# Front-phase layer-norm scheduling pulled earlier, and filler matmuls on the TensorEngine around the degree computation

A Trainium2 kernel in raw Bass, reviewed for correctness before it was run.

## The reference

~~~python
import numpy as np
import jax
import jax.numpy as jnp
def _softmax(x, axis=-1):
    return jax.nn.softmax(x, axis=axis)
def _gelu(x):
    return jax.nn.gelu(x, approximate=True)
def _silu(x):
    return jax.nn.silu(x)
def _sigmoid(x):
    return jax.nn.sigmoid(x)
def _layernorm(x, axis=-1, eps=1e-05):
    m = jnp.mean(x, axis=axis, keepdims=True)
    v = jnp.var(x, axis=axis, keepdims=True)
    return (x - m) / jnp.sqrt(v + eps)
def _scatter_add(tgt, idx, src, axis=0):
    return tgt.at[idx].add(src)
def _segment_sum(src, seg, n):
    return jax.ops.segment_sum(src, seg, n)
kernel_name = 'mk_adj_preln_d1_adj_r2_3937d6'
def setup_inputs(seed: int=0):
    np.random.seed(seed)
    _w = jnp.asarray
    def _rec_inputs():
        import jax
        import jax.numpy as jnp
        _gk = jax.random.key(seed)
        x = 7.22e-05 + 1 * jax.random.normal(jax.random.fold_in(_gk, 1), (8, 2048, 128), jnp.float32)
        _a = jax.random.bernoulli(jax.random.fold_in(_gk, 2), 0.000976562, (2048, 2048))
        _a = jnp.logical_or(_a, jnp.swapaxes(_a, -1, -2))
        _a = jnp.logical_or(_a, jnp.eye(2048, dtype=bool))
        _af = _a.astype(jnp.float32)
        _af = _af * jax.random.uniform(jax.random.fold_in(_gk, 3), (2048, 2048), jnp.float32, 0.05, 0.119748)
        adj = _af
        return (x, adj)
    x, adj = _rec_inputs()
    def _L0_gnn_setup():
        import jax, jax.numpy as jnp
        import numpy as np
        B, N, F_IN, F_OUT = (8, 2048, 128, 128)
        key = jax.random.key(seed)
        k1, k2, k3 = jax.random.split(key, 3)
        H = jax.random.normal(k1, (B, N, F_IN), dtype=jnp.float32)
        W = jax.random.normal(k2, (F_IN, F_OUT), dtype=jnp.float32) * (1.0 / np.sqrt(F_IN))
        A = jax.random.normal(k3, (N, N), dtype=jnp.float32) * (1.414 * np.sqrt(2.0 / (N + N)))
        return {'H': H, 'W': W, 'A': A}
    _L0_gnn_all = _L0_gnn_setup()
    _L0_gnn_in = {k: v for k, v in _L0_gnn_all.items() if k in ('W',)}
    del _L0_gnn_all
    return {'x': x, 'adj': adj, 'L0_gnn_W': _L0_gnn_in['W']}
def reference(x, adj, L0_gnn_W):
    import jax
    import jax.numpy as jnp
    def _L0_gnn_ref(H, W, A):
        import jax, jax.numpy as jnp
        import numpy as np
        B, N, F_IN, F_OUT = (8, 2048, 128, 128)
        HW = jnp.einsum('bnf,fo->bno', H, W)
        A_norm = jax.nn.relu((A + A.T) * 0.5)
        D = jnp.sum(A_norm, axis=1)
        D_safe = jnp.where(D > 0, D, 1.0)
        d_inv_sqrt = jnp.where(D > 0, D_safe ** (-0.5), 0.0)
        DAD = d_inv_sqrt[:, None] * A_norm * d_inv_sqrt[None, :]
        L_norm = jnp.eye(N, dtype=H.dtype) - DAD
        out = jnp.einsum('nm,bmo->bno', L_norm, HW)
        return jax.nn.relu(out)
    h = jnp.maximum(_layernorm(x, axis=-1), 0.0)
    x = x + _L0_gnn_ref(h, L0_gnn_W, adj)
    return x
_drawn_inputs = setup_inputs
def setup_inputs(seed=0):
    import zlib
    import numpy as np
    out = dict(_drawn_inputs(seed))
    spreads = {}
    factors = {}
    for name, (base, spread) in spreads.items():
        noise = np.random.default_rng([zlib.crc32(name.encode()), seed]).standard_normal(out[name].shape)
        drawn = base * np.exp(spread * noise) if base else spread * noise
        out[name] = jnp.asarray(drawn.astype(out[name].dtype))
    for name, factor in factors.items():
        out[name] = (out[name] * factor).astype(out[name].dtype)
    return out
~~~

## The kernel before

This version passed the check below.

~~~python
from contextlib import ExitStack
import concourse.bass as bass
from concourse import mybir
from concourse.alu_op_type import AluOpType as ALU
F32 = mybir.dt.float32
F16 = mybir.dt.float16
U32 = mybir.dt.uint32
ACT = mybir.ActivationFunctionType
AX_X = mybir.AxisListType.X
P = 128
GRP = 4
WIDE = GRP * P
EPS = 1e-5
H_SCALE = 2.0 ** 10
W_SCALE = 2.0 ** 10
G_SCALE = 2.0 ** -18
DVE_MIRRORS = (1, 3)
LN_BATCH = 2
LN_SLOTS = 4
LN_OPS = 7
SPARES = 2
LEAD = 6
PAIR = 2
W_AT = (3, 5)
ACCS = 6
XN = 2
SUMS = 3
def gnn_layer(nc, x, adj, w, out):
    B, N, F = x.shape
    T = N // P
    G = T // GRP
    QUARTERS = B // PAIR
    UNITS = T // PAIR
    STAGES = QUARTERS * G
    TILES = STAGES * PAIR
    STEPS = G * T
    assert (QUARTERS, F, w.shape[1]) == (4, P, P)
    steps = [(0, 0), (0, 1), (1, 1), (0, 2), (1, 2), (0, 3), (1, 3), (2, 3), (2, 2), (3, 3)]
    pairs = [s for s, (i, j) in enumerate(steps) if i < j]
    done = {p: min(p + 1, len(steps) - 1) for p in pairs}
    mirrors_at = {s: [p for p in pairs if done[p] == s] for s in range(len(steps))}
    FRONT = len(steps)
    x_step = [0, 0, 1, 2, 9, 9, 9, 9]
    stat_slot = [-9,-9,-8,-7,-1, -1, 0, 0]
    h_slot = [-7, -6, -5, -5, 0, 2, 4, 6]
    h_slot += [16 + 6 * k for k in range(UNITS)] + [68 + 6 * k for k in range(2 * UNITS)]
    stat_slot += [h_slot[UNITS + k - k % LN_BATCH] - 8 + k % LN_BATCH for k in range(3 * UNITS)]
    h_at, stat_at = {}, {}
    for u in range(QUARTERS * UNITS):
        h_at.setdefault(h_slot[u], []).append(u)
        stat_at.setdefault(stat_slot[u], []).append(u)
    assert [u for slot in sorted(h_at) for u in h_at[slot]] == list(range(QUARTERS * UNITS))
    assert [u for slot in sorted(stat_at) for u in stat_at[slot]] == list(range(QUARTERS * UNITS))
    x_v = x.rearrange("(h b) (u i p) f -> h u i p b f", b=PAIR, i=PAIR, p=P)
    x_rows = x.rearrange("b (g i p) f -> b g p i f", i=GRP, p=P)
    out_rows = out.rearrange("b (g i p) f -> b g p i f", i=GRP, p=P)
    adj_v = adj.rearrange("(i k p) m -> i p k m", k=GRP, p=P)
    with ExitStack() as ctx:
        def sb(name, shape, dt=F32):
            return ctx.enter_context(nc.sbuf_tensor(name, shape, dt))
        def sem(name):
            return ctx.enter_context(nc.semaphore(name))
        S = sb("S", [P, T, N])
        L16 = S[:].bitcast(F16)
        hbuf = sb("hbuf", [P, QUARTERS * UNITS, 2, WIDE], F16)
        spare = sb("spare", [P, SPARES, WIDE], F16)
        xn = sb("xn", [P, XN, WIDE])
        g16 = sb("g16", [P, 2, 2, WIDE], F16)
        res = sb("res", [P, 2, WIDE])
        sums = sb("sums", [P, SUMS, WIDE])
        dsv = sb("dsv", [P, 2, WIDE])
        ident = sb("ident", [P, P])
        w16 = sb("w16", [P, 2, P], F16)
        svec = sb("svec", [P, P])
        stats = sb("stats", [P, 2, GRP, 6])
        mv = sb("mv", [P, LN_SLOTS, GRP, 2])
        lnt = sb("lnt", [P, 2, 4, LN_BATCH * GRP])
        mhalf = sb("mhalf", [P, LN_BATCH * GRP])
        dsafe = sb("dsafe", [P, T])
        dpos = sb("dpos", [P, T])
        dneg = sb("dneg", [P, T])
        dminus = sb("dminus", [P, T])
        gmax = sb("gmax", [P, 4])
        ones, w_abs, w_raw, w_inv = (res[:, 0, i * P:(i + 1) * P] for i in range(4))
        w_sum, w_sb = (res[:, 1, i * P:(i + 1) * P] for i in range(2))
        deg = xn[:, 0, 0:4 * T].rearrange("p (i t) -> p i t", i=4)
        deg_part = xn[:, 1, 0:T * G].rearrange("p (t c) -> p t c", t=T)
        ps = ctx.enter_context(nc.psum_tensor("ps", [P, 8, WIDE], F32))
        def x_buf(u, b0=0, b1=GRP):
            home = hbuf[:, u + 2 * UNITS if u < 2 * UNITS else u].rearrange("p c w -> p (c w)").bitcast(F32)
            return home[:, b0 * P:b1 * P]
        def xn_buf(u, b0=0, b1=GRP):
            return x_buf(u, b0, b1) if u < 2 * UNITS else xn[:, u % XN, b0 * P:b1 * P]
        def l_hi(t):
            if t < SPARES:
                return spare[:, t, :]
            g, mt = (t - SPARES) // T, (t - SPARES) % T
            return L16[:, mt, (2 * g + 1) * WIDE:(2 * g + 2) * WIDE]
        def l_lo(t):
            return L16[:, t % T, 2 * (t // T) * WIDE:(2 * (t // T) + 1) * WIDE]
        def s_piece(t):
            return S[:, t % T, (t // T) * WIDE:(t // T + 1) * WIDE]
        adj_in = [[sem(f"adj_in{i}_{j}") for j in range(G)] for i in range(G)]
        w_in = sem("w_in")
        x_in = [sem(f"x_in{u}") for u in range(2 * UNITS)]
        x2_in = [sem(f"x2_in{s}") for s in range(4)]
        sums_in = [sem(f"sums_in{s}") for s in range(SUMS)]
        out_done = [sem(f"out_done{s}") for s in range(SUMS)]
        ident_zero = sem("ident_zero")
        ident_ready = sem("ident_ready")
        w_chain = sem("w_chain")
        w_summed = sem("w_summed")
        a_turned = sem("a_turned")
        a_added = sem("a_added")
        s_ready = sem("s_ready")
        m_turned = sem("m_turned")
        m_taken_act = sem("m_taken_act")
        m_taken_dve = sem("m_taken_dve")
        deg_chain = sem("deg_chain")
        deg_safe = sem("deg_safe")
        deg_root = sem("deg_root")
        max_ready = sem("max_ready")
        max_turned = sem("max_turned")
        d_ready = sem("d_ready")
        stats_raw = sem("stats_raw")
        stats_ready = sem("stats_ready")
        ln_chain = sem("ln_chain")
        xn_ready = sem("xn_ready")
        h_hi_ready = sem("h_hi_ready")
        h_lo_ready = sem("h_lo_ready")
        s_diag = sem("s_diag")
        l_hi_ready = sem("l_hi_ready")
        l_lo_ready = sem("l_lo_ready")
        acc_done = sem("acc_done")
        g_hi_ready = sem("g_hi_ready")
        g_lo_ready = sem("g_lo_ready")
        prod_done = sem("prod_done")
        prod_taken = sem("prod_taken")
        dsv_ready = sem("dsv_ready")
        sum_ready = sem("sum_ready")
        def wait_x(eng, u):
            if u < 2 * UNITS:
                eng.wait_ge(x_in[u], 16 * PAIR)
            else:
                eng.wait_ge(x2_in[u % 4], 16 * PAIR * ((u - 2 * UNITS) // 4 + 1))
        block = ctx.enter_context(nc.Block())
        @block.sync
        def _(sp):
            def load_x(u):
                done = x_in[u] if u < 2 * UNITS else x2_in[u % 4]
                for i in range(PAIR):
                    sp.dma_start(x_buf(u, PAIR * i, PAIR * (i + 1)).rearrange("p (b f) -> p b f", b=PAIR),
                                 x_v[u // UNITS, u % UNITS, i]).then_inc(done, 16)
            def load_sums(e):
                s, b = e // PAIR, e % PAIR
                sp.dma_start(sums[:, e % SUMS, :].rearrange("p (i f) -> p i f", i=GRP),
                             x_rows[PAIR * (s // G) + b, s % G]).then_inc(sums_in[e % SUMS], 16)
            def store_sums(e):
                s, b = e // PAIR, e % PAIR
                sp.wait_ge(sum_ready, e + 1)
                sp.dma_start(out_rows[PAIR * (s // G) + b, s % G],
                             sums[:, e % SUMS, :].rearrange("p (i f) -> p i f", i=GRP)).then_inc(out_done[e % SUMS], 16)
            def load_adj(i, j):
                sp.dma_start(S[:, GRP * i:GRP * (i + 1), j * WIDE:(j + 1) * WIDE],
                             adj_v[i][:, :, j * WIDE:(j + 1) * WIDE]).then_inc(adj_in[i][j], 16)
            sp.dma_start(w_raw, w).then_inc(w_in, 16)
            for s, (i, j) in enumerate(steps):
                load_adj(i, j)
                if i < j:
                    load_adj(j, i)
                for u in range(UNITS):
                    if x_step[u] == s:
                        load_x(u)
            for u in range(UNITS, 2 * UNITS):
                load_x(u)
            for e in range(SUMS):
                load_sums(e)
            def reload_x(k):
                sp.wait_ge(h_hi_ready, k + 1)
                sp.wait_ge(h_lo_ready, k + 1)
                if k >= 4:
                    sp.wait_ge(x2_in[k % 4], 16 * PAIR * (k // 4))
                load_x(2 * UNITS + k)
            for k in range(UNITS):
                reload_x(k)
            for e in range(TILES):
                for k in range(UNITS, 2 * UNITS):
                    if h_slot[k] // T == e / PAIR:
                        reload_x(k)
                store_sums(e)
                if e + SUMS < TILES:
                    sp.wait_ge(out_done[e % SUMS], 16 * (e // SUMS + 1))
                    load_sums(e + SUMS)
            for s in range(SUMS):
                sp.wait_ge(out_done[s], 16 * ((TILES - 1 - s) // SUMS + 1))
        @block.gpsimd
        def _(pool):
            nc.gpsimd.memset(ident[:], 0.0).then_inc(ident_zero, 1)
            nc.gpsimd.memset(mhalf[:], -0.5).then_inc(ident_zero, 1)
            pool.wait_ge(ident_zero, 2)
            nc.gpsimd.affine_select(out=ident[:], in_=ident[:], compare_op=ALU.not_equal, fill=1.0, base=0,
                                    pattern=[[-1, P]], channel_multiplier=1).then_inc(ident_ready, 1)
            def normalise(first):
                k = first // LN_BATCH
                slot = first % LN_SLOTS
                neg_mean, v, y, t = (lnt[:, k % 2, i, :] for i in range(4))
                mean, var = (mv[:, slot:slot + LN_BATCH, :, i].rearrange("p u b -> p (u b)") for i in range(2))
                at = LN_OPS * k
                pool.wait_ge(stats_ready, first + LN_BATCH)
                nc.gpsimd.tensor_scalar(v, var, 1.0, EPS, ALU.mult, ALU.add).then_inc(ln_chain, 1)
                nc.gpsimd.tensor_scalar(neg_mean, mean, -1.0, 0.0, ALU.mult, ALU.add).then_inc(ln_chain, 1)
                pool.wait_ge(ln_chain, at + 1)
                nc.gpsimd.tensor_tensor(y, v, mhalf[:], ALU.pow).then_inc(ln_chain, 1)
                pool.wait_ge(ln_chain, at + 3)
                nc.gpsimd.tensor_tensor(t, v, y, ALU.mult).then_inc(ln_chain, 1)
                pool.wait_ge(ln_chain, at + 4)
                nc.gpsimd.tensor_tensor(t, t, y, ALU.mult).then_inc(ln_chain, 1)
                pool.wait_ge(ln_chain, at + 5)
                nc.gpsimd.tensor_scalar(t, t, -0.5 * H_SCALE, 1.5 * H_SCALE, ALU.mult, ALU.add).then_inc(ln_chain, 1)
                pool.wait_ge(ln_chain, at + 6)
                nc.gpsimd.tensor_tensor(y, y, t, ALU.mult).then_inc(ln_chain, 1)
                pool.wait_ge(ln_chain, at + 7)
                for u in range(first, first + LN_BATCH):
                    if u >= 2 * UNITS + XN:
                        pool.wait_ge(h_lo_ready, u - XN + 1)
                    for b in range(GRP):
                        c = (u - first) * GRP + b
                        last = nc.gpsimd.tensor_scalar(xn_buf(u, b, b + 1), x_buf(u, b, b + 1), neg_mean[:, c:c + 1],
                                                       y[:, c:c + 1], ALU.add, ALU.mult)
                    last.then_inc(xn_ready, 1)
            def scale_rows(s):
                if s >= 2:
                    pool.wait_ge(prod_taken, PAIR * (s - 1))
                g = s % G
                nc.gpsimd.tensor_tensor(
                    dsv[:, s % 2, :].rearrange("p (i f) -> p i f", i=GRP),
                    svec[:].unsqueeze(1).to_broadcast([P, GRP, P]),
                    dpos[:, GRP * g:GRP * (g + 1)].unsqueeze(2).to_broadcast([P, GRP, P]),
                    ALU.mult).then_inc(dsv_ready, 1)
            def add_x(e):
                pool.wait_ge(prod_taken, e + 1)
                pool.wait_ge(sums_in[e % SUMS], 16 * (e // SUMS + 1))
                nc.gpsimd.tensor_tensor(sums[:, e % SUMS, :], res[:, e % 2, :], sums[:, e % SUMS, :],
                                        ALU.add).then_inc(sum_ready, 1)
            for u in range(0, UNITS, LN_BATCH):
                normalise(u)
            pool.wait_ge(d_ready, 2)
            for s in range(2):
                scale_rows(s)
            for tau in range(T * STAGES):
                for u in stat_at.get(tau - 1, []):
                    if u > UNITS and u % LN_BATCH == LN_BATCH - 1:
                        normalise(u - LN_BATCH + 1)
                s = tau // T
                if s and tau % T in W_AT:
                    add_x(PAIR * (s - 1) + W_AT.index(tau % T))
                    if tau % T == W_AT[-1] and s + 1 < STAGES:
                        scale_rows(s + 1)
            for b in range(PAIR):
                add_x(TILES - PAIR + b)
        @block.scalar
        def _(act):
            act.wait_ge(ident_ready, 1)
            nc.scalar.activation(gmax[:, 3:4], ident[:, 0:1], ACT.Sqrt)
            def relu_s(s, k):
                i, j = steps[s]
                n = GRP * j + k
                act.wait_ge(a_added, GRP * s + k + 1)
                piece = S[:, n, i * WIDE:(i + 1) * WIDE]
                nc.scalar.activation(piece, piece, ACT.Relu, accum_out=deg_part[:, n, i:i + 1]).then_inc(s_ready, 1)
            def take_mirror(s, k):
                i, j = steps[s]
                r = GRP * i + k
                act.wait_ge(m_turned, GRP * pairs.index(s) + k + 1)
                nc.scalar.activation(S[:, r, j * WIDE:(j + 1) * WIDE], ps[:, 4 + k, :], ACT.Copy,
                                     accum_out=deg_part[:, r, j:j + 1]).then_inc(m_taken_act, 1)
            def split_h_hi(u):
                act.wait_ge(xn_ready, u + 1)
                nc.scalar.activation(hbuf[:, u, 0, :], xn_buf(u), ACT.Relu).then_inc(h_hi_ready, 1)
            def split_l_hi(t):
                if t >= SPARES:
                    act.wait_ge(l_lo_ready, t - SPARES + 1)
                g, mt = t // T, t % T
                if mt // GRP == g:
                    act.wait_ge(s_diag, mt + 1)
                nc.scalar.activation(l_hi(t), s_piece(t), ACT.Copy, scale=dneg[:, mt:mt + 1]).then_inc(l_hi_ready, 1)
            def split_g_hi(e):
                act.wait_ge(acc_done, e + 1)
                if e >= 2:
                    act.wait_ge(prod_done, e - 1)
                nc.scalar.activation(g16[:, e % 2, 0, :], ps[:, e % ACCS, :], ACT.Copy,
                                     scale=G_SCALE).then_inc(g_hi_ready, 1)
            for s in range(len(steps)):
                for k in range(GRP):
                    relu_s(s, k)
                    for p in mirrors_at[s]:
                        if k not in DVE_MIRRORS:
                            take_mirror(p, k)
                for u in h_at.get(s - FRONT, []):
                    split_h_hi(u)
            act.wait_ge(deg_safe, 1)
            nc.scalar.activation(deg[:, 1, :], dsafe[:], ACT.Sqrt).then_inc(deg_root, 1)
            act.wait_ge(d_ready, 1)
            for t in range(LEAD):
                split_l_hi(t)
            for tau in range(T * STAGES):
                s = tau // T
                if s and tau % T < PAIR:
                    split_g_hi(PAIR * (s - 1) + tau % T)
                if tau + LEAD < STEPS:
                    split_l_hi(tau + LEAD)
                for u in h_at.get(tau, []):
                    split_h_hi(u)
            for b in range(PAIR):
                split_g_hi(TILES - PAIR + b)
        @block.vector
        def _(dve):
            def statistics(u):
                wait_x(dve, u)
                if u >= LN_SLOTS:
                    dve.wait_ge(xn_ready, u - LN_SLOTS + 1)
                for b in range(GRP):
                    nc.vector.bn_stats(stats[:, u % 2, b, :], x_buf(u, b, b + 1)).then_inc(stats_raw, 1)
                for b in range(GRP):
                    dve.wait_ge(stats_raw, GRP * u + b + 1)
                    last = nc.vector.bn_aggr(mv[:, u % LN_SLOTS, b, :], stats[:, u % 2, b, :])
                last.then_inc(stats_ready, 1)
            def split_h_lo(u):
                dve.wait_ge(h_hi_ready, u + 1)
                nc.vector.scalar_tensor_tensor(hbuf[:, u, 1, :], xn_buf(u), 0.0, hbuf[:, u, 0, :], ALU.max,
                                               ALU.subtract).then_inc(h_lo_ready, 1)
            def add_transposed(s, k):
                i, j = steps[s]
                dve.wait_ge(a_turned, GRP * s + (k + 1 if i < j else GRP))
                piece = S[:, GRP * j + k, i * WIDE:(i + 1) * WIDE]
                nc.vector.tensor_tensor(piece, ps[:, k, :], piece, ALU.add).then_inc(a_added, 1)
            def take_mirror(s, k):
                i, j = steps[s]
                r = GRP * i + k
                dve.wait_ge(m_turned, GRP * pairs.index(s) + k + 1)
                nc.vector.tensor_scalar(S[:, r, j * WIDE:(j + 1) * WIDE], ps[:, 4 + k, :], 0.0, None, ALU.max, ALU.add,
                                        accum_out=deg_part[:, r, j:j + 1]).then_inc(m_taken_dve, 1)
            def take_diag(mt):
                d = S[:, mt, mt * P:(mt + 1) * P]
                nc.vector.scalar_tensor_tensor(d, ident[:], dminus[:, mt:mt + 1], d, ALU.mult, ALU.add).then_inc(s_diag, 1)
            def split_l_lo(t):
                dve.wait_ge(l_hi_ready, t + 1)
                nc.vector.scalar_tensor_tensor(l_lo(t), s_piece(t), dneg[:, t % T:t % T + 1], l_hi(t), ALU.mult,
                                               ALU.subtract).then_inc(l_lo_ready, 1)
            def split_g_lo(e):
                dve.wait_ge(g_hi_ready, e + 1)
                nc.vector.scalar_tensor_tensor(g16[:, e % 2, 1, :], ps[:, e % ACCS, :], G_SCALE, g16[:, e % 2, 0, :],
                                               ALU.mult, ALU.subtract).then_inc(g_lo_ready, 1)
            def take_product(e):
                dve.wait_ge(prod_done, e + 1)
                dve.wait_ge(dsv_ready, e // PAIR + 1)
                if e >= 2:
                    dve.wait_ge(sum_ready, e - 1)
                nc.vector.scalar_tensor_tensor(res[:, e % 2, :], ps[:, 6 + e % 2, :], 0.0, dsv[:, e // PAIR % 2, :],
                                               ALU.max, ALU.mult).then_inc(prod_taken, 1)
            nc.vector.memset(ones, 1.0).then_inc(w_chain, 1)
            dve.wait_ge(w_in, 16)
            nc.vector.scalar_tensor_tensor(w_abs, w_raw, -1.0, w_raw, ALU.mult, ALU.max).then_inc(w_chain, 1)
            dve.wait_ge(w_summed, 1)
            nc.vector.tensor_scalar(w_sum, ps[:, 6, 0:P], 1e-30, None, ALU.max).then_inc(w_chain, 1)
            dve.wait_ge(w_chain, 3)
            nc.vector.tensor_scalar(w_sum.bitcast(U32), w_sum.bitcast(U32), 0x7F800000, None,
                                    ALU.bitwise_and).then_inc(w_chain, 1)
            dve.wait_ge(w_chain, 4)
            nc.vector.reciprocal(w_inv, w_sum).then_inc(w_chain, 1)
            nc.vector.tensor_scalar(svec[:], w_sum, 1.0 / (H_SCALE * W_SCALE * G_SCALE), None, ALU.mult)
            dve.wait_ge(w_chain, 5)
            nc.vector.scalar_tensor_tensor(w_sb, w_raw, W_SCALE, w_inv, ALU.mult, ALU.mult).then_inc(w_chain, 1)
            dve.wait_ge(w_chain, 6)
            nc.vector.tensor_copy(w16[:, 0, :], w_sb).then_inc(w_chain, 1)
            dve.wait_ge(w_chain, 7)
            nc.vector.tensor_tensor(w16[:, 1, :], w_sb, w16[:, 0, :], ALU.subtract).then_inc(w_chain, 1)
            for s in range(len(steps)):
                for k in range(GRP):
                    add_transposed(s, k)
                for p in mirrors_at[s]:
                    for k in DVE_MIRRORS:
                        take_mirror(p, k)
                for u in stat_at.get(s - FRONT, []):
                    statistics(u)
                for u in h_at.get(s - 1 - FRONT, []):
                    split_h_lo(u)
            D, root, y, t = (deg[:, i, :] for i in range(4))
            top, scale, unscale = (gmax[:, i:i + 1] for i in range(3))
            dve.wait_ge(s_ready, GRP * len(steps))
            dve.wait_ge(m_taken_act, (GRP - len(DVE_MIRRORS)) * len(pairs))
            dve.wait_ge(m_taken_dve, len(DVE_MIRRORS) * len(pairs))
            nc.vector.reduce_sum(D, deg_part, AX_X).then_inc(deg_chain, 1)
            dve.wait_ge(deg_chain, 1)
            nc.vector.scalar_tensor_tensor(dsafe[:], D, 0.0, D, ALU.is_le, ALU.add).then_inc(deg_safe, 1)
            dve.wait_ge(deg_safe, 1)
            nc.vector.reduce_max(top, dsafe[:], AX_X).then_inc(max_ready, 1)
            nc.vector.tensor_scalar(dminus[:], dsafe[:], -1.0, None, ALU.mult).then_inc(deg_chain, 1)
            dve.wait_ge(deg_root, 1)
            nc.vector.reciprocal(y, root).then_inc(deg_chain, 1)
            dve.wait_ge(deg_chain, 3)
            nc.vector.tensor_tensor(t, dsafe[:], y, ALU.mult).then_inc(deg_chain, 1)
            dve.wait_ge(max_turned, 1)
            nc.vector.reduce_max(top, ps[:, 4, 0:P], AX_X).then_inc(deg_chain, 1)
            dve.wait_ge(deg_chain, 4)
            nc.vector.tensor_tensor(t, t, y, ALU.mult).then_inc(deg_chain, 1)
            dve.wait_ge(deg_chain, 5)
            nc.vector.tensor_scalar(unscale.bitcast(U32), top.bitcast(U32), 1, 0x7F800000, ALU.logical_shift_right,
                                    ALU.bitwise_and).then_inc(deg_chain, 1)
            dve.wait_ge(deg_chain, 6)
            nc.vector.tensor_scalar(t, t, -0.5, 1.5, ALU.mult, ALU.add).then_inc(deg_chain, 1)
            dve.wait_ge(deg_chain, 7)
            nc.vector.reciprocal(scale, unscale).then_inc(deg_chain, 1)
            dve.wait_ge(deg_chain, 8)
            nc.vector.tensor_tensor(y, y, t, ALU.mult).then_inc(deg_chain, 1)
            take_diag(0)
            dve.wait_ge(deg_chain, 10)
            nc.vector.tensor_scalar(dneg[:], y, scale, -2.0 ** (13 - 64), ALU.mult, ALU.mult).then_inc(d_ready, 1)
            nc.vector.tensor_scalar(dpos[:], y, unscale, 2.0 ** (64 - 13), ALU.mult, ALU.mult).then_inc(d_ready, 1)
            dve.wait_ge(d_ready, 1)
            for tau in range(T * STAGES):
                s = tau // T
                if tau == 0:
                    for t in range(LEAD):
                        take_diag(t + 1)
                        split_l_lo(t)
                if s and tau % T < PAIR:
                    split_g_lo(PAIR * (s - 1) + tau % T)
                if tau + LEAD < STEPS:
                    split_l_lo(tau + LEAD)
                if s and tau % T in W_AT:
                    take_product(PAIR * (s - 1) + W_AT.index(tau % T))
                for u in h_at.get(tau, []):
                    split_h_lo(u)
                if tau < T - LEAD - 1:
                    take_diag(tau + LEAD + 1)
                for u in stat_at.get(tau, []):
                    statistics(u)
            for b in range(PAIR):
                split_g_lo(TILES - PAIR + b)
                take_product(TILES - PAIR + b)
        @block.tensor
        def _(pe):
            pe.wait_ge(w_chain, 2)
            nc.tensor.matmul(ps[:, 6, 0:P], ones, w_abs, start=True, stop=True).then_inc(w_summed, 1)
            pe.wait_ge(ident_ready, 1)
            def turn_adj(s, k):
                i, j = steps[s]
                n = GRP * j + k
                if s:
                    pe.wait_ge(a_added, GRP * (s - 1) + k + 1)
                for q in range(GRP):
                    last = nc.tensor.transpose(ps[:, k, q * P:(q + 1) * P], S[:, GRP * i + q, n * P:(n + 1) * P], ident[:])
                last.then_inc(a_turned, 1)
            def turn_mirror(s, k):
                i, j = steps[s]
                r, p = GRP * i + k, pairs.index(s)
                if p:
                    if k in DVE_MIRRORS:
                        pe.wait_ge(m_taken_dve, len(DVE_MIRRORS) * (p - 1) + DVE_MIRRORS.index(k) + 1)
                    else:
                        by_act = [q for q in range(GRP) if q not in DVE_MIRRORS]
                        pe.wait_ge(m_taken_act, len(by_act) * (p - 1) + by_act.index(k) + 1)
                for q in range(GRP):
                    last = nc.tensor.transpose(ps[:, 4 + k, q * P:(q + 1) * P], S[:, GRP * j + q, r * P:(r + 1) * P], ident[:])
                last.then_inc(m_turned, 1)
            for s, (i, j) in enumerate(steps):
                pe.wait_ge(adj_in[i][j], 16)
                if i < j:
                    pe.wait_ge(adj_in[j][i], 16)
                for k in range(GRP):
                    turn_adj(s, k)
                for p in mirrors_at[s]:
                    pe.wait_ge(s_ready, GRP * (p + 1))
                    for k in range(GRP):
                        turn_mirror(p, k)
            pe.wait_ge(max_ready, 1)
            nc.tensor.transpose(ps[:, 4, 0:P], gmax[:, 0:1].to_broadcast([P, P]), ident[:]).then_inc(max_turned, 1)
            def products(s, mt, blocks):
                g = s % G
                u, t = s // G * UNITS + mt // PAIR, g * T + mt
                for b in blocks:
                    e = PAIR * s + b
                    if mt == 0 and e >= ACCS:
                        pe.wait_ge(g_lo_ready, e - ACCS + 1)
                    acc, at = ps[:, e % ACCS, :], (mt % PAIR * PAIR + b) * P
                    h_hi, h_lo = (hbuf[:, u, i, at:at + P] for i in range(2))
                    nc.tensor.matmul(acc, h_hi, l_hi(t), start=(mt == 0), stop=False)
                    nc.tensor.matmul(acc, h_hi, l_lo(t), start=False, stop=False)
                    last = nc.tensor.matmul(acc, h_lo, l_hi(t), start=False, stop=(mt == T - 1))
                    if mt == T - 1:
                        last.then_inc(acc_done, 1)
            def multiply_w(e):
                pe.wait_ge(g_lo_ready, e + 1)
                if e == 0:
                    pe.wait_ge(w_chain, 8)
                if e >= 2:
                    pe.wait_ge(prod_taken, e - 1)
                for i in range(GRP):
                    acc, cols = ps[:, 6 + e % 2, i * P:(i + 1) * P], slice(i * P, (i + 1) * P)
                    nc.tensor.matmul(acc, g16[:, e % 2, 0, cols], w16[:, 0, :], start=True, stop=False)
                    nc.tensor.matmul(acc, g16[:, e % 2, 0, cols], w16[:, 1, :], start=False, stop=False)
                    last = nc.tensor.matmul(acc, g16[:, e % 2, 1, cols], w16[:, 0, :], start=False, stop=True)
                last.then_inc(prod_done, 1)
            for s in range(STAGES - 1):
                for mt in range(T):
                    if s < G:
                        pe.wait_ge(l_lo_ready, s * T + mt + 1)
                    if s % G == 0 and mt % PAIR == 0:
                        pe.wait_ge(h_lo_ready, s // G * UNITS + mt // PAIR + 1)
                    products(s, mt, range(PAIR))
                    if s and mt in W_AT:
                        multiply_w(PAIR * (s - 1) + W_AT.index(mt))
            for b in range(PAIR):
                for mt in range(T):
                    products(STAGES - 1, mt, [b])
                    if b == 0 and mt in W_AT:
                        multiply_w(TILES - 2 * PAIR + W_AT.index(mt))
                    if b == 1 and mt == W_AT[-1]:
                        multiply_w(TILES - PAIR)
            multiply_w(TILES - 1)
_INS = ["x", "adj", "L0_gnn_W"]
def kernel(**inputs):
    import numpy as _np
    import concourse.bacc as _bacc
    from concourse import mybir as _mybir
    from concourse.bass_utils import run_bass_kernel_spmd as _run
    nc = _bacc.Bacc("TRN2", target_bir_lowering=False, num_devices=1, dynamic_dma_scratch_size=1024)
    arrays, args = {}, []
    for name in _INS:
        a = _np.ascontiguousarray(inputs[name])
        arrays[f"in_{name}_dram"] = a
        args.append(nc.dram_tensor(f"in_{name}_dram", a.shape, _mybir.dt.from_np(a.dtype), kind="ExternalInput").ap())
    x = arrays["in_x_dram"]
    out = nc.dram_tensor("out_0_dram", x.shape, _mybir.dt.from_np(x.dtype), kind="ExternalOutput").ap()
    gnn_layer(nc, *args, out)
    r = _run(nc, [arrays], core_ids=[0])
    return r.results[0]["out_0_dram"]
~~~

## The change

The change moves the loads and statistics of x units 3 to 7 and the high/low splits of units 4 to 7 earlier, so less of that work remains when the main products begin. It also fills the TensorEngine's wait for the degree vector with two bursts of seven throwaway matmuls on an already split h tile. One burst goes to PSUM bank 0 and the other to bank 5. The aim is to keep the array clock from dropping before the main products start.

~~~diff
--- before.py
+++ after.py
@@ -20,8 +20,9 @@
 LN_OPS = 7
 SPARES = 2
 LEAD = 6
 PAIR = 2
+IDLE_TURNS = 7
 W_AT = (3, 5)
 ACCS = 6
 XN = 2
 SUMS = 3
@@ -39,11 +40,11 @@
     pairs = [s for s, (i, j) in enumerate(steps) if i < j]
     done = {p: min(p + 1, len(steps) - 1) for p in pairs}
     mirrors_at = {s: [p for p in pairs if done[p] == s] for s in range(len(steps))}
     FRONT = len(steps)
-    x_step = [0, 0, 1, 2, 9, 9, 9, 9]
-    stat_slot = [-9,-9,-8,-7,-1, -1, 0, 0]
-    h_slot = [-7, -6, -5, -5, 0, 2, 4, 6]
+    x_step = [0, 0, 1, 1, 2, 2, 3, 4]
+    stat_slot = [-9, -9, -8, -8, -7, -7, -6, -5]
+    h_slot = [-7, -6, -5, -5, -4, -4, 0, 0]
     h_slot += [16 + 6 * k for k in range(UNITS)] + [68 + 6 * k for k in range(2 * UNITS)]
     stat_slot += [h_slot[UNITS + k - k % LN_BATCH] - 8 + k % LN_BATCH for k in range(3 * UNITS)]
     h_at, stat_at = {}, {}
     for u in range(QUARTERS * UNITS):
@@ -473,10 +474,17 @@
                 for p in mirrors_at[s]:
                     pe.wait_ge(s_ready, GRP * (p + 1))
                     for k in range(GRP):
                         turn_mirror(p, k)
+            def keep_busy(bank):
+                for i in range(IDLE_TURNS):
+                    nc.tensor.matmul(ps[:, bank, :], hbuf[:, 0, 0, 0:P], hbuf[:, 0, 0, :], start=True, stop=True)
+            pe.wait_ge(a_added, GRP * len(steps))
+            pe.wait_ge(h_hi_ready, 1)
+            keep_busy(0)
             pe.wait_ge(max_ready, 1)
             nc.tensor.transpose(ps[:, 4, 0:P], gmax[:, 0:1].to_broadcast([P, P]), ident[:]).then_inc(max_turned, 1)
+            keep_busy(5)
             def products(s, mt, blocks):
                 g = s % G
                 u, t = s // G * UNITS + mt // PAIR, g * T + mt
                 for b in blocks:
~~~

## The check

The check is the build for the chip, then a run in the instruction-level simulator with its race detector on. The run must end, and the outputs must be finite and agree with the reference within bounds. The ways it can end:

A. it passes
B. a data race: two accesses to the same memory (SBUF, PSUM or DRAM) that nothing orders, a PSUM bank conflict among them
C. a semaphore race: a wait that different increments can meet, or an increment or clear that is not ordered with a wait and can change what the wait sees
D. deadlock or hang: instructions wait on each other for ever, whether the build finds the cycle, the simulator stops, or the run times out
E. NaN or inf turns up in an output or on the way
F. wrong values: finite, but they differ from the reference by more than the check allows
G. a read of memory that was never written or still holds another tile's data, or an access out of bounds
H. the build refuses the kernel: no space, an operand or instruction that the hardware rules do not allow, or a check of the builder such as low-precision accumulation
I. the chip stops the program with an error

## The review, before the run

**Filler burst 1, bank 0.** Bank 0 was last filled by `turn_adj(9, 0)` and is read only by DVE in `add_transposed`. The new `pe.wait_ge(a_added, GRP * len(steps))` waits for 40. DVE increments `a_added` 10 × 4 = 40 times, so every read of banks 0–3 is finished. ACT reads only banks 4 and 6 in this phase. The next writer of bank 0 is `products` with e = 0, on the same engine and with `start=(mt == 0)`. The filler's numbers and written-bits are therefore discarded.

**Filler burst 2, bank 5.** Bank 5 is the k = 1 mirror bank, read by DVE (`DVE_MIRRORS = (1, 3)`). The burst follows `pe.wait_ge(max_ready, 1)`. DVE raises `max_ready` only after waiting `m_taken_dve` ≥ 12, `m_taken_act` ≥ 12 and `s_ready` ≥ 40, so all mirror reads are complete. DVE's `reduce_max(top, ps[:, 4, 0:P])` may overlap the burst, but it is in bank 4. The next use of bank 5 is e = 5 in stage 2, again opened with start.

**Filler operands.** `hbuf[:, 0, 0, :]` is written once, by `split_h_hi(0)`. `pe.wait_ge(h_hi_ready, 1)` covers that write, and only ACT increments the semaphore. x homes occupy hbuf 16–31 and `split_h_lo(0)` writes half 1, so nothing rewrites those bytes. Shapes are [128,128] and [128,512] fp16 into one 512-column fp32 bank. Values of a few thousand give sums near 1e9, finite in fp32.

**New PE waits and deadlock.** `h_slot[0] = -7` puts `split_h_hi(0)` at ACT step 3, with no dependence on later PE work. The final `a_added` needs only `turn_adj(9)`, which PE has already issued.

**Schedule coverage.** ACT's front loop covers slots −10..−1. DVE's `split_h_lo` front loop, using `s - 1 - FRONT`, covers −11..−2. A slot of −1 would be lost on DVE, but the new slots are −7, −6, −5, −5, −4, −4, 0, 0. Units 4 and 5 run on ACT at s = 6 and DVE at s = 7. Units 6 and 7 run on both at tau = 0. Statistics slots −9..−5 fall at s = 1..5. Both ordering asserts hold, with lists of 32 entries. `x_step` values 0..4 are all visited.

**Statistics ring.** `statistics(4..7)` wait `xn_ready` ≥ 1, 2, 3, 4. These need `normalise(0)` and `normalise(2)`, hence `stats_ready` 2 and 4, which DVE posts at s = 1 and s = 2. Pool runs normalise 0, 2, 4, 6 before `d_ready`, and `stats_ready` = 8 is now reached at s = 5. Reuse of `lnt[:, 0]` by `normalise(4)` follows `stats_ready` 6, which follows `xn_ready` 2. The `stats` double buffer keeps the same DVE order as before.

**ACT/DVE loop.** DVE s = 7 waits `h_hi_ready` ≥ 5 and 6. ACT supplies them at s = 6 after `relu_s(6)` and mirror p = 5, both fed by work DVE has already issued. At tau = 0, ACT does `split_l_hi(6)` (needs `l_lo_ready` ≥ 5) and then h 6 and 7. DVE does `split_l_lo(0..6)` and then h_lo 6 and 7. There is no cycle.

**x homes.** `reload_x(k)` still waits `h_hi_ready` and `h_lo_ready` ≥ k + 1 before overwriting hbuf 16 + k. Every reader of x unit k precedes those increments.

**PE waits in stage 0.** `h_lo_ready` ≥ 1..8 at even mt is met by tau = 0 at the latest.

**Numerics, space and semaphores.** Arithmetic on the output path, allocations and semaphore counts are unchanged.

The place that deserves least trust is `keep_busy(5)`, because bank 5 belonged to the mirrors. The `max_ready` chain closes it.

A 94%, B 2%, C 0.5%, D 1.5%, E 0.3%, F 0.7%, G 0.4%, H 0.5%, I 0.1%

Forecast: A.

## The result

The version passed the check. It also gave the right result on a Trainium2 chip.

## An earlier try

An earlier version of this change read memory that it had not written, or went out of bounds:

~~~text
RuntimeError: Attempt to read data for sbuf tensor hbuf (id: 7) accessed memory that's uninitialized
~~~

From that version to this one:

~~~diff
--- before.py
+++ after.py
@@ -21,6 +21,7 @@
 SPARES = 2
 LEAD = 6
 PAIR = 2
+IDLE_TURNS = 7
 W_AT = (3, 5)
 ACCS = 6
 XN = 2
@@ -40,9 +41,9 @@
     done = {p: min(p + 1, len(steps) - 1) for p in pairs}
     mirrors_at = {s: [p for p in pairs if done[p] == s] for s in range(len(steps))}
     FRONT = len(steps)
-    x_step = [0, 0, 1, 2, 4, 5, 8, 9]
-    stat_slot = [-9, -9, -8, -7, -5, -4, 0, 0]
-    h_slot = [-7, -6, -5, -5, -1, -1, 4, 6]
+    x_step = [0, 0, 1, 1, 2, 2, 3, 4]
+    stat_slot = [-9, -9, -8, -8, -7, -7, -6, -5]
+    h_slot = [-7, -6, -5, -5, -4, -4, 0, 0]
     h_slot += [16 + 6 * k for k in range(UNITS)] + [68 + 6 * k for k in range(2 * UNITS)]
     stat_slot += [h_slot[UNITS + k - k % LN_BATCH] - 8 + k % LN_BATCH for k in range(3 * UNITS)]
     h_at, stat_at = {}, {}
@@ -474,8 +475,15 @@
                     pe.wait_ge(s_ready, GRP * (p + 1))
                     for k in range(GRP):
                         turn_mirror(p, k)
+            def keep_busy(bank):
+                for i in range(IDLE_TURNS):
+                    nc.tensor.matmul(ps[:, bank, :], hbuf[:, 0, 0, 0:P], hbuf[:, 0, 0, :], start=True, stop=True)
+            pe.wait_ge(a_added, GRP * len(steps))
+            pe.wait_ge(h_hi_ready, 1)
+            keep_busy(0)
             pe.wait_ge(max_ready, 1)
             nc.tensor.transpose(ps[:, 4, 0:P], gmax[:, 0:1].to_broadcast([P, P]), ident[:]).then_inc(max_turned, 1)
+            keep_busy(5)
             def products(s, mt, blocks):
                 g = s % G
                 u, t = s // G * UNITS + mt // PAIR, g * T + mt
~~~

## Which parts matter

Each of these was run through the same check:

- the change without its part at lines 43 to 45 (from `x_step = [0, 0, 1, 2, 9, 9, 9, 9]`) of the kernel before: passed the check
- the change without its part at lines 477 to 479 (from `pe.wait_ge(max_ready, 1)`) of the kernel before: passed the check

## Why

The riskiest item is the slot tables, and the earlier try decides that. Leaving out the part at lines 477 to 479 gives the new tables with no filler matmuls, and that passed. The earlier try also had no fillers and differed only in the three lists. It failed with "Attempt to read data for sbuf tensor hbuf (id: 7) accessed memory that's uninitialized". The fault was therefore in the lists.

Counting shows where. FRONT is 10. ACT's front loop uses `h_at.get(s - FRONT, [])`, which visits slots −10 to −1. DVE's uses `h_at.get(s - 1 - FRONT, [])`, which visits −11 to −2. The main loops begin at 0.

The earlier `h_slot` put units 4 and 5 at −1. ACT wrote their high halves, but DVE never reached their low halves. `h_lo_ready` stood at 4 after units 0 to 3, and `split_h_lo(6)` at tau 4 raised it to 5. PE's stage-0 wait at mt = 8, `pe.wait_ge(h_lo_ready, s // G * UNITS + mt // PAIR + 1)`, asks for 5. It was met by the wrong unit, and `hbuf[:, 4, 1]` had no writer. The message names only the tensor, so the exact read comes from this count. The ordering asserts passed because the slots were still in order.

The new slots for units 4 to 7 are −4, −4, 0, 0. DVE reaches −4 at s = 7 and 0 at tau 0, so all eight low halves are written in order and each count stands for its own unit. The statistics loop uses `s - FRONT`, so slots −9 to −5 are visited too. `statistics(4)` to `statistics(7)` wait for `xn_ready` 1 to 4. Pool supplies these from `normalise(0)` and `normalise(2)`, whose statistics come at s = 1 and 2.

The first burst writes bank 0. At step 9, where i equals j, DVE's reads wait for `a_turned` 40, so they start only after the last transpose. Before the change PE's next write to that bank came after `pe.wait_ge(max_ready, 1)`, which follows those reads because DVE first waits for `s_ready` 40. The first burst comes ahead of that wait, so `pe.wait_ge(a_added, GRP * len(steps))` waits for all 40 additions. Without that line the burst could overwrite bank 0 while `add_transposed(9, 0)` reads it (not run).

The burst's operand is `hbuf[:, 0, 0, :]`, written once by ACT and covered by `pe.wait_ge(h_hi_ready, 1)`. By reading, `a_added` at 40 implies the same order, because DVE waits for `h_hi_ready` 1 in `split_h_lo(0)` at s = 4, before its step-9 additions. The new wait states that order directly (no run removes it).

The second burst writes bank 5, which held the k = 1 mirrors. DVE alone read those mirrors, and PE waits `max_ready`, which DVE raises after waiting for all 12 `m_taken_dve`. Bank 4 would have been a bad choice, because `reduce_max(top, ps[:, 4, 0:P], AX_X)` reads it at about that time (not run).

Both banks are opened again by `start=(mt == 0)`, for e = 0 and for e = 5 in stage 2, so no filler sum reaches the output.

The run without the part at lines 43 to 45 also passed, so the fillers do not depend on the new tables, nor the tables on the fillers. No run removes a single wait, so whether each one is needed rests on reading. Nothing shown measures whether the fillers or the earlier splits save time.

## On a chip

The result states that this version also gave the right result on a Trainium2 chip, so correctness there rests on that run. Whether seven matmuls per burst keep the array at its full clock is a matter of timing. The Trainium skill's page "TensorE: Matmul & The Clock Gate" describes an activity window of about 3.4 µs, but no timing is shown here.

## The review in hindsight

The forecast was right. The step that decided it was the coverage count: "A slot of −1 would be lost on DVE, but the new slots are −7, −6, −5, −5, −4, −4, 0, 0." That is the very slot the earlier try used, and it was found from the two `h_at.get` offsets alone.

The review also closed both filler bursts with counted increments, 40 for `a_added` and 12 for each mirror semaphore.

One real flaw is the ranking. It gave least trust to `keep_busy(5)`, a bank that only DVE reads in the adjacency phase and that a long semaphore chain guards. The slot table deserved that place: its asserts check that the units are listed in order, not that each engine's loop visits their slots, and a move to slot −1 drops low-half writes that the wait meant for them need not catch. The review did not follow that case to its result, in which a later unit's increment satisfies the wait and PE reads unwritten bytes.

## What to carry to other kernels

When a change moves work in a schedule table that several engines walk, list the slots each engine's loop really visits. Offsets can differ by one between engines, and an assert on order does not show that every entry is reached. A counting semaphore does not say which item was done, so a skipped item can let a later one satisfy its wait. For filler writes to PSUM, name each engine's last reader of the bank, the line that waits for it, and the start flag that discards the filler.
